# Rework of the first chunk's prologue: index source for the first gathers, PSUM buffers for the first layer-0 pass, and where and on which engine the first x0 rows are saved

A Trainium2 kernel in raw Bass, reviewed for correctness before it was run.

## The reference

~~~python
import numpy as np
import jax
import jax.numpy as jnp
def _softmax(x, axis=-1):
    return jax.nn.softmax(x, axis=axis)
def _gelu(x):
    return jax.nn.gelu(x, approximate=True)
def _silu(x):
    return jax.nn.silu(x)
def _sigmoid(x):
    return jax.nn.sigmoid(x)
def _layernorm(x, axis=-1, eps=1e-05):
    m = jnp.mean(x, axis=axis, keepdims=True)
    v = jnp.var(x, axis=axis, keepdims=True)
    return (x - m) / jnp.sqrt(v + eps)
def _scatter_add(tgt, idx, src, axis=0):
    return tgt.at[idx].add(src)
def _segment_sum(src, seg, n):
    return jax.ops.segment_sum(src, seg, n)
kernel_name = 'mk_dlrm_tower_d1_rec_r8_2dd2ba'
def setup_inputs(seed: int=0):
    np.random.seed(seed)
    _w = jnp.asarray
    def _rec_inputs():
        import jax
        import jax.numpy as jnp
        _tk = jax.random.key(seed)
        dense_ctx = jax.random.normal(jax.random.fold_in(_tk, 190), (512, 16), jnp.float32)
        ids = jnp.stack([jax.random.randint(jax.random.fold_in(_tk, 200 + f), (512,), 0, v, jnp.int32) for f, v in enumerate([1000, 1250, 125000, 1000, 1000, 1000, 1000, 125000, 1000, 12500, 12500, 12500, 1000, 1000, 1250, 125000, 1250, 1250, 1000, 12500, 125000, 12500, 1250, 125000, 125000, 125000, 1000, 1000, 1250, 1000, 1000, 1250])], axis=1)
        tbl_0 = 0.05 * jax.random.normal(jax.random.fold_in(_tk, 500 + 0), (1000, 16), jnp.float32)
        tbl_1 = 0.05 * jax.random.normal(jax.random.fold_in(_tk, 500 + 1), (1250, 16), jnp.float32)
        tbl_2 = 0.05 * jax.random.normal(jax.random.fold_in(_tk, 500 + 2), (125000, 16), jnp.float32)
        tbl_3 = 0.05 * jax.random.normal(jax.random.fold_in(_tk, 500 + 3), (1000, 16), jnp.float32)
        tbl_4 = 0.05 * jax.random.normal(jax.random.fold_in(_tk, 500 + 4), (1000, 16), jnp.float32)
        tbl_5 = 0.05 * jax.random.normal(jax.random.fold_in(_tk, 500 + 5), (1000, 16), jnp.float32)
        tbl_6 = 0.05 * jax.random.normal(jax.random.fold_in(_tk, 500 + 6), (1000, 16), jnp.float32)
        tbl_7 = 0.05 * jax.random.normal(jax.random.fold_in(_tk, 500 + 7), (125000, 16), jnp.float32)
        tbl_8 = 0.05 * jax.random.normal(jax.random.fold_in(_tk, 500 + 8), (1000, 16), jnp.float32)
        tbl_9 = 0.05 * jax.random.normal(jax.random.fold_in(_tk, 500 + 9), (12500, 16), jnp.float32)
        tbl_10 = 0.05 * jax.random.normal(jax.random.fold_in(_tk, 500 + 10), (12500, 16), jnp.float32)
        tbl_11 = 0.05 * jax.random.normal(jax.random.fold_in(_tk, 500 + 11), (12500, 16), jnp.float32)
        tbl_12 = 0.05 * jax.random.normal(jax.random.fold_in(_tk, 500 + 12), (1000, 16), jnp.float32)
        tbl_13 = 0.05 * jax.random.normal(jax.random.fold_in(_tk, 500 + 13), (1000, 16), jnp.float32)
        tbl_14 = 0.05 * jax.random.normal(jax.random.fold_in(_tk, 500 + 14), (1250, 16), jnp.float32)
        tbl_15 = 0.05 * jax.random.normal(jax.random.fold_in(_tk, 500 + 15), (125000, 16), jnp.float32)
        tbl_16 = 0.05 * jax.random.normal(jax.random.fold_in(_tk, 500 + 16), (1250, 16), jnp.float32)
        tbl_17 = 0.05 * jax.random.normal(jax.random.fold_in(_tk, 500 + 17), (1250, 16), jnp.float32)
        tbl_18 = 0.05 * jax.random.normal(jax.random.fold_in(_tk, 500 + 18), (1000, 16), jnp.float32)
        tbl_19 = 0.05 * jax.random.normal(jax.random.fold_in(_tk, 500 + 19), (12500, 16), jnp.float32)
        tbl_20 = 0.05 * jax.random.normal(jax.random.fold_in(_tk, 500 + 20), (125000, 16), jnp.float32)
        tbl_21 = 0.05 * jax.random.normal(jax.random.fold_in(_tk, 500 + 21), (12500, 16), jnp.float32)
        tbl_22 = 0.05 * jax.random.normal(jax.random.fold_in(_tk, 500 + 22), (1250, 16), jnp.float32)
        tbl_23 = 0.05 * jax.random.normal(jax.random.fold_in(_tk, 500 + 23), (125000, 16), jnp.float32)
        tbl_24 = 0.05 * jax.random.normal(jax.random.fold_in(_tk, 500 + 24), (125000, 16), jnp.float32)
        tbl_25 = 0.05 * jax.random.normal(jax.random.fold_in(_tk, 500 + 25), (125000, 16), jnp.float32)
        tbl_26 = 0.05 * jax.random.normal(jax.random.fold_in(_tk, 500 + 26), (1000, 16), jnp.float32)
        tbl_27 = 0.05 * jax.random.normal(jax.random.fold_in(_tk, 500 + 27), (1000, 16), jnp.float32)
        tbl_28 = 0.05 * jax.random.normal(jax.random.fold_in(_tk, 500 + 28), (1250, 16), jnp.float32)
        tbl_29 = 0.05 * jax.random.normal(jax.random.fold_in(_tk, 500 + 29), (1000, 16), jnp.float32)
        tbl_30 = 0.05 * jax.random.normal(jax.random.fold_in(_tk, 500 + 30), (1000, 16), jnp.float32)
        tbl_31 = 0.05 * jax.random.normal(jax.random.fold_in(_tk, 500 + 31), (1250, 16), jnp.float32)
        _rk = jax.random.fold_in(_tk, 7)
        W_top1 = 0.0693375 * jax.random.normal(jax.random.fold_in(_tk, 801), (208, 512), jnp.float32)
        W_top2 = 0.0441942 * jax.random.normal(jax.random.fold_in(_tk, 802), (512, 256), jnp.float32)
        W_top3 = 0.0625 * jax.random.normal(jax.random.fold_in(_tk, 803), (256, 1), jnp.float32)
        b_top1 = jnp.zeros((512,), jnp.float32)
        b_top2 = jnp.zeros((256,), jnp.float32)
        return (dense_ctx, ids, tbl_0, tbl_1, tbl_2, tbl_3, tbl_4, tbl_5, tbl_6, tbl_7, tbl_8, tbl_9, tbl_10, tbl_11, tbl_12, tbl_13, tbl_14, tbl_15, tbl_16, tbl_17, tbl_18, tbl_19, tbl_20, tbl_21, tbl_22, tbl_23, tbl_24, tbl_25, tbl_26, tbl_27, tbl_28, tbl_29, tbl_30, tbl_31, W_top1, b_top1, W_top2, b_top2, W_top3)
    dense_ctx, ids, tbl_0, tbl_1, tbl_2, tbl_3, tbl_4, tbl_5, tbl_6, tbl_7, tbl_8, tbl_9, tbl_10, tbl_11, tbl_12, tbl_13, tbl_14, tbl_15, tbl_16, tbl_17, tbl_18, tbl_19, tbl_20, tbl_21, tbl_22, tbl_23, tbl_24, tbl_25, tbl_26, tbl_27, tbl_28, tbl_29, tbl_30, tbl_31, W_top1, b_top1, W_top2, b_top2, W_top3 = _rec_inputs()
    def _L0_rec_setup():
        import jax, jax.numpy as jnp
        import numpy as np
        B, M, D = (2048, 32, 16)
        LAYERS = [64, 64, 64]
        key = jax.random.key(seed)
        ks = jax.random.split(key, 4)
        inp = {'embeddings': jax.random.normal(ks[0], (B, M, D), dtype=jnp.float32)}
        hk_1 = M
        for i, hk in enumerate(LAYERS):
            scale = (2.0 / (M * hk_1 + hk)) ** 0.5
            inp[f'W{i}'] = jax.random.normal(ks[i + 1], (M, hk_1, hk), dtype=jnp.float32) * scale
            hk_1 = hk
        return inp
    _L0_rec_all = _L0_rec_setup()
    _L0_rec_in = {k: v for k, v in _L0_rec_all.items() if k in ('W0', 'W1', 'W2')}
    del _L0_rec_all
    return {'dense_ctx': dense_ctx, 'ids': ids, 'tbl_0': tbl_0, 'tbl_1': tbl_1, 'tbl_2': tbl_2, 'tbl_3': tbl_3, 'tbl_4': tbl_4, 'tbl_5': tbl_5, 'tbl_6': tbl_6, 'tbl_7': tbl_7, 'tbl_8': tbl_8, 'tbl_9': tbl_9, 'tbl_10': tbl_10, 'tbl_11': tbl_11, 'tbl_12': tbl_12, 'tbl_13': tbl_13, 'tbl_14': tbl_14, 'tbl_15': tbl_15, 'tbl_16': tbl_16, 'tbl_17': tbl_17, 'tbl_18': tbl_18, 'tbl_19': tbl_19, 'tbl_20': tbl_20, 'tbl_21': tbl_21, 'tbl_22': tbl_22, 'tbl_23': tbl_23, 'tbl_24': tbl_24, 'tbl_25': tbl_25, 'tbl_26': tbl_26, 'tbl_27': tbl_27, 'tbl_28': tbl_28, 'tbl_29': tbl_29, 'tbl_30': tbl_30, 'tbl_31': tbl_31, 'W_top1': W_top1, 'b_top1': b_top1, 'W_top2': W_top2, 'b_top2': b_top2, 'W_top3': W_top3, 'L0_rec_W0': _L0_rec_in['W0'], 'L0_rec_W1': _L0_rec_in['W1'], 'L0_rec_W2': _L0_rec_in['W2']}
def reference(dense_ctx, ids, tbl_0, tbl_1, tbl_2, tbl_3, tbl_4, tbl_5, tbl_6, tbl_7, tbl_8, tbl_9, tbl_10, tbl_11, tbl_12, tbl_13, tbl_14, tbl_15, tbl_16, tbl_17, tbl_18, tbl_19, tbl_20, tbl_21, tbl_22, tbl_23, tbl_24, tbl_25, tbl_26, tbl_27, tbl_28, tbl_29, tbl_30, tbl_31, W_top1, b_top1, W_top2, b_top2, W_top3, L0_rec_W0, L0_rec_W1, L0_rec_W2):
    import jax
    import jax.numpy as jnp
    def _L0_rec_ref(embeddings, W0, W1, W2):
        import jax, jax.numpy as jnp
        import numpy as np
        B, M, D = (2048, 32, 16)
        LAYERS = [64, 64, 64]
        x0 = embeddings
        xk = x0
        outs = []
        for W in (W0, W1, W2):
            xk = jax.nn.relu(jnp.einsum('bmd,bhd,mhk->bkd', x0, xk, W))
            outs.append(jnp.sum(xk, axis=2))
        return jnp.concatenate(outs, axis=1)
    e = jnp.stack([tbl_0[ids[:, 0]], tbl_1[ids[:, 1]], tbl_2[ids[:, 2]], tbl_3[ids[:, 3]], tbl_4[ids[:, 4]], tbl_5[ids[:, 5]], tbl_6[ids[:, 6]], tbl_7[ids[:, 7]], tbl_8[ids[:, 8]], tbl_9[ids[:, 9]], tbl_10[ids[:, 10]], tbl_11[ids[:, 11]], tbl_12[ids[:, 12]], tbl_13[ids[:, 13]], tbl_14[ids[:, 14]], tbl_15[ids[:, 15]], tbl_16[ids[:, 16]], tbl_17[ids[:, 17]], tbl_18[ids[:, 18]], tbl_19[ids[:, 19]], tbl_20[ids[:, 20]], tbl_21[ids[:, 21]], tbl_22[ids[:, 22]], tbl_23[ids[:, 23]], tbl_24[ids[:, 24]], tbl_25[ids[:, 25]], tbl_26[ids[:, 26]], tbl_27[ids[:, 27]], tbl_28[ids[:, 28]], tbl_29[ids[:, 29]], tbl_30[ids[:, 30]], tbl_31[ids[:, 31]]], axis=1)
    z = _L0_rec_ref(e, L0_rec_W0, L0_rec_W1, L0_rec_W2)
    z = z.reshape(z.shape[0], -1)
    h = jnp.concatenate([z, dense_ctx], axis=1)
    h = jnp.maximum(h @ W_top1 + b_top1, 0.0)
    h = jnp.maximum(h @ W_top2 + b_top2, 0.0)
    y = h @ W_top3
    return y
_drawn_inputs = setup_inputs
def setup_inputs(seed=0):
    import zlib
    import numpy as np
    out = dict(_drawn_inputs(seed))
    spreads = {'b_top1': (0.0, 2.0), 'b_top2': (0.0, 0.8)}
    factors = {'tbl_0': 8.0,
     'tbl_1': 8.0,
     'tbl_2': 8.0,
     'tbl_3': 8.0,
     'tbl_4': 8.0,
     'tbl_5': 8.0,
     'tbl_6': 8.0,
     'tbl_7': 8.0,
     'tbl_8': 8.0,
     'tbl_9': 8.0,
     'tbl_10': 8.0,
     'tbl_11': 8.0,
     'tbl_12': 8.0,
     'tbl_13': 8.0,
     'tbl_14': 8.0,
     'tbl_15': 8.0,
     'tbl_16': 8.0,
     'tbl_17': 8.0,
     'tbl_18': 8.0,
     'tbl_19': 8.0,
     'tbl_20': 8.0,
     'tbl_21': 8.0,
     'tbl_22': 8.0,
     'tbl_23': 8.0,
     'tbl_24': 8.0,
     'tbl_25': 8.0,
     'tbl_26': 8.0,
     'tbl_27': 8.0,
     'tbl_28': 8.0,
     'tbl_29': 8.0,
     'tbl_30': 8.0,
     'tbl_31': 8.0,
     'L0_rec_W0': 3.468,
     'L0_rec_W1': 8.0,
     'L0_rec_W2': 8.0,
     'dense_ctx': 7.331}
    for name, (base, spread) in spreads.items():
        noise = np.random.default_rng([zlib.crc32(name.encode()), seed]).standard_normal(out[name].shape)
        drawn = base * np.exp(spread * noise) if base else spread * noise
        out[name] = jnp.asarray(drawn.astype(out[name].dtype))
    for name, factor in factors.items():
        out[name] = (out[name] * factor).astype(out[name].dtype)
    return out
~~~

## The kernel before

This version passed the check below.

~~~python
from contextlib import ExitStack
import concourse.bass as bass
from concourse import mybir
B, M, D, K = 512, 32, 16, 64
P = 128
NCH = B // P
GRP = 512
PAIR = 2 * GRP
COLS = P * D
NT0 = M // 2 // 4 + 1
NQ = NT0 - 1
NT = M * K // P
TG = 2
NG = NT // TG
AHEAD = 2
HOLD = 2
H1, H2 = 512, 256
RING_V = 5
RING_G = 2
RING_A = 2
class Plan:
    def __init__(self, phases, pool_tiles, gathers, l0_pair1, split, turn, spread, l0_pair0, sums):
        self.phases, self.pool_tiles = phases, pool_tiles
        self.gathers = gathers
        self.l0_pair1 = l0_pair1
        self.split, self.turn, self.spread = split, turn, spread
        self.l0_pair0 = l0_pair0
        self.sums = sums
        self.vector, self.pool = {}, {}
        v = g = 0
        for ph in phases:
            for t in range(NT):
                self.vector[ph, t], self.pool[ph, t] = v, g
                if self.by_pool(ph, t):
                    g += 1
                else:
                    v += 1
        self.vector_total, self.pool_total = v, g
    def by_pool(self, ph, t):
        return t in self.pool_tiles[ph]
    def vector_after(self, ph, t):
        return self.vector[ph, t] + (not self.by_pool(ph, t))
    def pool_after(self, ph, t):
        return self.pool[ph, t] + self.by_pool(ph, t)
WARM = 34
STEPS = (0, 12, 28, M)
EARLY = STEPS[1]
GATHERS_BEFORE = (6, 9)
BODY = Plan(phases=[(1, 0), (1, 1), (2, 0), (2, 1)],
            pool_tiles={(1, 0): (7, 13), (1, 1): (2, 5, 8, 11, 14), (2, 0): (2, 5, 8, 11, 14), (2, 1): (5, 11)},
            gathers={(1, 0): (9, 8), (1, 1): (0, 0, 0, 0, 0), (2, 0): (0, 0, 0, 0, 0)},
            l0_pair1=[((1, 0), t) for t in (0, 2, 4, 6, 8, 10)],
            split=[((1, 1), 11), ((1, 1), 14)], turn=((2, 0), 3), spread=[((2, 0), 9), ((2, 0), 11)],
            l0_pair0=[((2, 1), t) for t in (0, 2, 4, 6, 8, 10)],
            sums={((1, 0), 5): (0, 0), ((1, 1), 3): (0, 1), ((1, 1), 7): (1, 0), ((2, 0), 6): (1, 1),
                  ((2, 1), 6): (2, 0)})
FIRST = Plan(phases=BODY.phases,
             pool_tiles={(1, 0): (6, 11), (1, 1): (7, 10, 13), (2, 0): (1, 3, 5, 8, 10, 12, 14), (2, 1): (5, 11)},
             gathers={(1, 0): (2, 4), (1, 1): (11, 0, 0), (2, 0): (0,) * 7},
             l0_pair1=BODY.l0_pair1, split=BODY.split, turn=BODY.turn, spread=BODY.spread,
             l0_pair0=BODY.l0_pair0, sums=BODY.sums)
LAST = Plan(phases=BODY.phases,
            pool_tiles={(1, 0): (2, 5, 8, 11, 14), (1, 1): (2, 5, 8, 11, 14), (2, 0): (2, 5, 8, 11, 14),
                        (2, 1): (3, 6, 9, 12, 14)},
            gathers=None, l0_pair1=BODY.l0_pair1, split=[], turn=None, spread=[], l0_pair0=[], sums=BODY.sums)
SUM_BEFORE = ((1, 0), 3)
VN, GN = BODY.vector_total, BODY.pool_total
AN = 2 * NT0
assert VN % RING_V == 0 and GN % RING_G == 0 and AN % RING_A == 0
assert (FIRST.vector_total, FIRST.pool_total) == (VN, GN)
assert FIRST.phases[3] == BODY.phases[3] and FIRST.pool_tiles[2, 1] == BODY.pool_tiles[2, 1]
assert sum(sum(g) for g in FIRST.gathers.values()) == sum(sum(g) for g in BODY.gathers.values()) \
    == M - sum(GATHERS_BEFORE)
def cin_tower(nc, ids, tables, spread, w0, w0_t, w0_diag, w0_mh, w0_hm, w1, w2, w_top1, b_top1,
              w_top2, b_top2, w_top3, dense_t, out):
    f32, bf16, i32 = mybir.dt.float32, mybir.dt.bfloat16, mybir.dt.int32
    ALU, ACT, AX = mybir.AluOpType, mybir.ActivationFunctionType, mybir.AxisListType
    ctx = ExitStack()
    with ctx:
        def sb(name, shape, dt=f32):
            return ctx.enter_context(nc.sbuf_tensor(name, shape, dt))
        def ps(name, shape, dt=f32):
            return ctx.enter_context(nc.psum_tensor(name, shape, dt))
        def sem(name):
            return ctx.enter_context(nc.semaphore(name))
        x0_dram = nc.dram_tensor("x0_dram", (NCH, 2, M, PAIR), f32, kind="Internal").ap()
        x0b = sb("x0b", [P, 2, NT, PAIR])
        w1_sb = sb("w1_sb", [P, NT, K])
        w2_sb = sb("w2_sb", [P, NT, K])
        w0_sb = sb("w0_sb", [P, NT0, K])
        spread_sb = sb("spread_sb", [P, NT0 + 1, P], bf16)
        ids_all = sb("ids_all", [P, NCH, M], i32)
        ids_sb = sb("ids_sb", [P, M], i32)
        rows = sb("rows", [P, M, D])
        parts = sb("parts", [P, D, 4, M], bf16)
        parts_t = sb("parts_t", [P, COLS], bf16)
        x0_rows = sb("x0_rows", [2 * M, PAIR])
        x_pool = sb("x_pool", [P, 2, PAIR])
        z_v = sb("z_v", [P, RING_V, PAIR])
        z_g = sb("z_g", [P, RING_G, PAIR])
        z_a = sb("z_a", [P, RING_A, PAIR])
        x3 = sb("x3", [P, PAIR])
        features = sb("features", [P, 2, B])
        wt1_b = sb("wt1_b", [P, H1])
        b1_sb = sb("b1_sb", [P, H1 // P])
        b2_sb = sb("b2_sb", [P, H2 // P])
        d_part = x3[:, 0:P]
        early = x0b[:, 1, :, :].rearrange("p t c -> p (t c)")
        w0_all = early[0:M, 0:M * K]
        w0_all_t = early[0:M, M * K:2 * M * K]
        w0_sum = early[0:M, 2 * M * K:2 * M * K + K]
        w0_twice = early[0:M, 2 * M * K + K:2 * M * K + 2 * K]
        w0_add = early[:, 2 * M * K + 2 * K:2 * M * K + 2 * K + (NT0 - 1) * K].rearrange("p (t k) -> p t k", k=K)
        late = x0b[:, 0, :, :].rearrange("p t c -> p (t c)")
        wt1_a = late[:, 0:H1]
        wt2 = late[:, 3072:4096].rearrange("p (t n) -> p t n", n=H2)
        wt3 = late[:, 4096:4098]
        h1 = late[:, 5120:5120 + H1 // P * B].rearrange("p (t c) -> p t c", c=B)
        h2 = late[:, 7168:7168 + H2 // P * B].rearrange("p (t c) -> p t c", c=B)
        y_sb = late[:, 8192:8192 + P]
        acc = ps("acc", [P, 2, GRP])
        x_ps = ps("x_ps", [P, 2, PAIR])
        q_ps = ps("q_ps", [P, PAIR])
        turned = q_ps[:, :].bitcast(bf16)
        ids_in, ids_ready = sem("ids_in"), sem("ids_ready")
        consts_in, w0_in, w1_in, w2_in, top_in = (sem(n) for n in ("consts_in", "w0_in", "w1_in", "w2_in", "top_in"))
        zero_done, w0_step, w0_ready = sem("zero_done"), sem("w0_step"), sem("w0_ready")
        gathered = sem("gathered")
        part0_done, rest1_done, part1_done = sem("part0_done"), sem("rest1_done"), sem("part1_done")
        split_done = sem("split_done")
        turn_done, parts_t_done = sem("turn_done"), sem("parts_t_done")
        spread_done, x0_rows_done = sem("spread_done"), sem("x0_rows_done")
        x0_stored = [sem(f"x0_stored_{p}") for p in range(2)]
        x0b_in = [[sem(f"x0b_in_{p}_{g}") for g in range(NG)] for p in range(2)]
        q_ready = sem("q_ready")
        z_v_made, z_g_made, z_a_made = sem("z_v_made"), sem("z_g_made"), sem("z_a_made")
        z_v_free, z_g_free, z_a_free = sem("z_v_free"), sem("z_g_free"), sem("z_a_free")
        x_ps_done = [sem(f"x_ps_done_{p}") for p in range(2)]
        acts_out = [sem(f"acts_out_{p}") for p in range(2)]
        acts_free = [sem(f"acts_free_{p}") for p in range(2)]
        gathered_step = [sem(f"gathered_step_{i}") for i in range(2)]
        top_b_in, part2_early = sem("top_b_in"), sem("part2_early")
        turn_early, parts_t_early = sem("turn_early"), sem("parts_t_early")
        spread_early, x0_rows_early = sem("spread_early"), sem("x0_rows_early")
        early_stored = [sem(f"early_stored_{p}") for p in range(2)]
        parts_t_first = sem("parts_t_first")
        x_ps_half = sem("x_ps_half")
        d_part_done = sem("d_part_done")
        mlp_mm, mlp_act, y_done, y_out = sem("mlp_mm"), sem("mlp_act"), sem("y_done"), sem("y_out")
        sp_step, pool_step = sem("sp_step"), sem("pool_step")
        def q_buffer(pair, j):
            return q_ps[:, :] if j % 2 == 1 else x_ps[:, pair, :]
        def layer0_z(n, first):
            return z_v[:, n % NQ, :] if first else z_a[:, n % RING_A, :]
        def all_gathered(c):
            return 16 * M * (c + 1) - 16 * STEPS[2]
        def steps_at(hooks, ph, t):
            for at, step in hooks:
                if at == (ph, t):
                    step()
        block = ctx.enter_context(nc.Block())
        @block.sync
        def _(sp):
            def store(c, p, lo=0):
                sp.wait_ge(x0_rows_done, 2 * c + p + 1)
                sp.sem_inc(sp_step, 1)
                sp.dma_start(x0_dram[c, p, lo:M, :], x0_rows[M * p + lo:M * p + M, :]).then_inc(x0_stored[p], 16)
            def load(c, p, g):
                for t in range(TG * g, TG * (g + 1)):
                    src = x0_dram[c, p, 2 * t:2 * t + 2, :]
                    src = src.rearrange("m (o n) -> m o n", o=1).to_broadcast([2, K, PAIR])
                    sp.dma_start(x0b[:, p, t, :], src).then_inc(x0b_in[p][g], 16)
            def x0_round_trip(c):
                for p in range(2):
                    store(c, p)
                for p in range(2):
                    sp.wait_ge(x0_stored[p], 16 * (c + 1))
                    sp.sem_inc(sp_step, 1)
                    for g in range(NG):
                        at = (2, p), TG * g + TG - 1
                        sp.wait_ge(z_v_made, (c - 1) * VN + max(FIRST.vector_after(*at), BODY.vector_after(*at)))
                        sp.sem_inc(sp_step, 1)
                        sp.wait_ge(z_g_made, (c - 1) * GN + max(FIRST.pool_after(*at), BODY.pool_after(*at)))
                        sp.sem_inc(sp_step, 1)
                        load(c, p, g)
            sp.dma_start(ids_all[:, :, :], ids.rearrange("(c p) f -> p c f", p=P)).then_inc(ids_in, 16)
            for p in range(2):
                sp.wait_ge(x0_rows_early, p + 1)
                sp.dma_start(x0_dram[0, p, 0:EARLY, :], x0_rows[M * p:M * p + EARLY, :]).then_inc(early_stored[p], 16)
            early_groups = EARLY // 2 // TG
            order = [(p, g) for gs in (range(early_groups), range(early_groups, NG)) for p in range(2) for g in gs]
            for i, (p, g) in enumerate(order):
                if i == HOLD:
                    sp.wait_ge(gathered, all_gathered(0))
                if i == 2 * early_groups - 1:
                    store(0, 0, EARLY)
                if i == 2 * early_groups + 1:
                    store(0, 1, EARLY)
                if i >= AHEAD:
                    before_p, before_g = order[i - AHEAD]
                    sp.wait_ge(x0b_in[before_p][before_g], 16 * TG)
                if i == early_groups:
                    sp.wait_ge(w0_ready, 1)
                if g == 0:
                    sp.wait_ge(early_stored[p], 16)
                elif g == early_groups:
                    sp.wait_ge(x0_stored[p], 16)
                load(0, p, g)
            with sp.Fori(0, NCH - 1) as c:
                x0_round_trip(c + 1)
            sp.wait_ge(z_v_made, (NCH - 1) * VN + LAST.vector_after((2, 0), NT - 1))
            sp.wait_ge(z_g_made, (NCH - 1) * GN + LAST.pool_after((2, 0), NT - 1))
            sp.dma_start(wt1_a, w_top1[0:P, :]).then_inc(top_in, 16)
            sp.dma_start(wt2, w_top2.rearrange("(t p) n -> p t n", p=P)).then_inc(top_in, 16)
            sp.dma_start(wt3, w_top3).then_inc(top_in, 16)
            sp.wait_ge(y_done, 1)
            sp.dma_start(out.rearrange("(c b) o -> c (o b)", b=P), y_sb[0:P:P // NCH, :]).then_inc(y_out, 16)
            sp.wait_ge(y_out, 16)
        @block.gpsimd
        def _(pool):
            def start_gathers(c):
                if isinstance(c, int) and c == 0:
                    pool.wait_ge(ids_in, 16)
                    pool.tensor_copy(ids_sb[:, :], ids_all[:, 0, :]).then_inc(ids_ready, 1)
                    pool.wait_ge(ids_ready, 1)
                    return
                pool.wait_ge(gathered, all_gathered(c - 1))
                pool.tensor_copy(ids_sb[:, :], ids_all[:, bass.ds(c, 1), :].rearrange("p c f -> p (c f)"))\
                    .then_inc(ids_ready, 1)
                pool.wait_ge(ids_ready, c + 1)
                pool.sem_inc(pool_step, 1)
                pool.wait_ge(split_done, c)
                pool.sem_inc(pool_step, 1)
            def gather(f, done=gathered):
                pool.indirect_dma_start(rows[:, f, :], None, tables[f],
                                        bass.IndirectOffsetOnAxis(ids_sb[:, f:f + 1], 0)).then_inc(done, 16)
            def phase(ph, c, count, field, gathers=None):
                layer, p = ph
                for n, t in enumerate(count.pool_tiles[ph]):
                    for _ in range(gathers[n] if gathers else 0):
                        gather(field)
                        field += 1
                    if n == 0:
                        pool.wait_ge(acts_out[p], 3 * c + layer + p)
                    pool.wait_ge(x0b_in[p][t // TG], 16 * TG * (c + 1))
                    k = count.pool[ph, t]
                    pool.wait_ge(z_g_free, c * GN + k + 1)
                    pool.tensor_tensor(z_g[:, k % RING_G, :], x_pool[:, p, :], x0b[:, p, t, :],
                                       ALU.mult).then_inc(z_g_made, 1)
                return field
            def from_layer1(c, count, field):
                for ph in count.phases[:3]:
                    field = phase(ph, c, count, field, count.gathers and count.gathers[ph])
            start_gathers(0)
            for f in range(M):
                gather(f, gathered_step[0] if f < STEPS[1] else gathered_step[1] if f < STEPS[2] else gathered)
            start_gathers(1)
            for f in range(sum(GATHERS_BEFORE)):
                gather(f)
            from_layer1(0, FIRST, sum(GATHERS_BEFORE))
            with pool.Fori(1, NCH - 1) as c:
                start_gathers(c + 1)
                field = phase((2, 1), c - 1, BODY, 0, GATHERS_BEFORE)
                from_layer1(c, BODY, field)
            phase((2, 1), NCH - 2, BODY, 0)
            from_layer1(NCH - 1, LAST, 0)
            phase((2, 1), NCH - 1, LAST, 0)
        @block.scalar
        def _(act):
            act.dma_start(spread_sb[:, :, :], spread.rearrange("t k p -> k t p")).then_inc(consts_in, 16)
            act.dma_start(w0_sb[:, 0:NT0 - 1, :], w0_mh.rearrange("(t p) k -> p t k", p=P)).then_inc(w0_in, 16)
            act.dma_start(w0_add, w0_hm.rearrange("(t p) k -> p t k", p=P)).then_inc(w0_in, 16)
            act.dma_start(w0_all, w0.rearrange("m h k -> m (h k)")).then_inc(w0_in, 16)
            act.dma_start(w0_all_t, w0_t.rearrange("m h k -> m (h k)")).then_inc(w0_in, 16)
            act.dma_start(w0_twice, w0_diag).then_inc(w0_in, 16)
            act.dma_start(w1_sb[:, :, :], w1.rearrange("(t p) k -> p t k", p=P)).then_inc(w1_in, 16)
            act.dma_start(w2_sb[:, :, :], w2.rearrange("(t p) k -> p t k", p=P)).then_inc(w2_in, 16)
            act.wait_ge(zero_done, 4)
            act.dma_start(wt1_b[0:K + D, :], w_top1[P:3 * K + D, :]).then_inc(top_b_in, 16)
            act.dma_start(features[K:K + D, 1, :], dense_t).then_inc(top_b_in, 16)
            act.dma_start(b1_sb[:, :], b_top1).then_inc(consts_in, 16)
            act.dma_start(b2_sb[:, :], b_top2).then_inc(consts_in, 16)
            def part0(lo=0, hi=M):
                act.activation(parts[:, :, 0, lo:hi].rearrange("p d m -> p m d"), rows[:, lo:hi, :],
                               ACT.Copy).then_inc(part0_done, 1)
            def part1(lo=0, hi=M):
                act.activation(parts[:, :, 1, lo:hi].rearrange("p d m -> p m d"), rows[:, lo:hi, :],
                               ACT.Copy).then_inc(part1_done, 1)
            def turn(c, p):
                act.wait_ge(turn_done, 2 * c + p + 1)
                act.activation(parts_t[:, p * PAIR:(p + 1) * PAIR], turned[:, p * PAIR:(p + 1) * PAIR],
                               ACT.Copy).then_inc(parts_t_done, 1)
            def save_x0(c, p):
                act.wait_ge(spread_done, 2 * c + p + 1)
                act.activation(x0_rows[M * p:M * p + M, :], q_ps[0:M, :], ACT.Copy).then_inc(x0_rows_done, 1)
            def squares(c, p):
                first = isinstance(c, int) and (c, p) == (0, 0)
                for t in range(NT0):
                    n = p * NT0 + t
                    if not first:
                        act.wait_ge(z_a_free, c * AN + n + 1)
                    elif t == NQ:
                        act.wait_ge(z_a_free, RING_A + 1)
                    if t < NQ:
                        act.wait_ge(q_ready, (c * 2 + p) * NQ + t + 1)
                        act.activation(layer0_z(n, first), q_buffer(p, t), ACT.Square).then_inc(z_a_made, 1)
                    else:
                        act.wait_ge(x0_rows_done, 2 * c + p + 1)
                        act.activation(layer0_z(n, first)[0:M, :], x0_rows[M * p:M * p + M, :],
                                       ACT.Square).then_inc(z_a_made, 1)
            def evict(layer, p, c, count=None):
                if layer == 0:
                    act.wait_ge(z_a_free, RING_A + c * AN + (p + 1) * NT0)
                else:
                    act.wait_ge(z_v_free, RING_V + c * VN + count.vector_after((layer, p), NT - 1))
                def relu(dst, half, groups=(0, 1)):
                    for grp in groups:
                        last = act.activation(dst[half * K:(half + 1) * K, grp * GRP:(grp + 1) * GRP],
                                              acc[grp * K:(grp + 1) * K, p, :], ACT.Relu)
                    return last
                if isinstance(c, int) and (c, layer, p) == (0, 0, 0):
                    relu(x_ps[:, p, :], 0, [0])
                    relu(x_ps[:, p, :], 1, [0]).then_inc(x_ps_done[p], 1)
                    act.wait_ge(x_ps_half, 1)
                elif layer < 2:
                    relu(x_ps[:, p, :], 0)
                    relu(x_ps[:, p, :], 1).then_inc(x_ps_done[p], 1)
                act.wait_ge(acts_free[p], 3 * c + layer + 1)
                if layer < 2:
                    relu(x_pool[:, p, :], 0)
                    relu(x_pool[:, p, :], 1).then_inc(acts_out[p], 1)
                else:
                    relu(x3, p).then_inc(acts_out[p], 1)
            act.sem_inc(acts_out[1], 1)
            for i, done in enumerate((*gathered_step, gathered)):
                lo, hi = STEPS[i:i + 2]
                if i == 1:
                    act.wait_ge(turn_early, 1)
                act.wait_ge(done, 16 * (hi - lo))
                part0(lo, hi)
                act.wait_ge(rest1_done, i + 1)
                part1(lo, hi)
            turn(0, 0)
            squares(0, 0)
            evict(0, 0, 0)
            def next_split(c):
                act.wait_ge(gathered, all_gathered(c + 1))
                part0()
                act.wait_ge(rest1_done, c + 4)
                part1()
            def next_x0(c):
                turn(c + 1, 0)
                turn(c + 1, 1)
                save_x0(c + 1, 0)
                save_x0(c + 1, 1)
            def chunk(c, count, last):
                squares(c, 1)
                evict(0, 1, c)
                evict(1, 0, c, count)
                if not last:
                    next_split(c)
                evict(1, 1, c, count)
                if not last:
                    next_x0(c)
                evict(2, 0, c, count)
                if not last:
                    squares(c + 1, 0)
                    evict(0, 0, c + 1)
                evict(2, 1, c, count)
            chunk(0, FIRST, False)
            with act.Fori(1, NCH - 1) as c:
                chunk(c, BODY, False)
            chunk(NCH - 1, LAST, True)
            act.wait_ge(consts_in, 48)
            for n in range(H1 // P):
                act.wait_ge(mlp_mm, n + 1)
                act.activation(h1[:, n, :], x_ps[:, n // 2, (n % 2) * GRP:(n % 2 + 1) * GRP], ACT.Relu,
                               bias=b1_sb[:, n:n + 1]).then_inc(mlp_act, 1)
            for n in range(H2 // P):
                act.wait_ge(mlp_mm, H1 // P + n + 1)
                act.activation(h2[:, n, :], q_ps[:, n * GRP:(n + 1) * GRP], ACT.Relu,
                               bias=b2_sb[:, n:n + 1]).then_inc(mlp_act, 1)
            act.wait_ge(mlp_mm, (H1 + H2) // P + 1)
            act.activation(y_sb, acc[:, 0, 0:P], ACT.Copy).then_inc(y_done, 1)
        @block.vector
        def _(dve):
            dve.memset(parts[:, :, :, :], 0.0).then_inc(zero_done, 1)
            dve.memset(w0_sb[:, NQ, :], 0.0).then_inc(zero_done, 1)
            dve.memset(wt1_b[K:P, :], 0.0).then_inc(zero_done, 1)
            dve.memset(features[K:P, 1, :], 0.0).then_inc(zero_done, 1)
            for p in range(2):
                dve.sem_inc(acts_free[p], 1)
            dve.wait_ge(w0_in, 80)
            w0_pairs = w0_sb[:, 0:NT0 - 1, :]
            dve.tensor_tensor(w0_pairs, w0_pairs, w0_add, ALU.add).then_inc(w0_step, 1)
            dve.tensor_tensor(w0_all, w0_all, w0_all_t, ALU.add).then_inc(w0_step, 1)
            dve.wait_ge(w0_step, 2)
            dve.tensor_scalar(w0_pairs, w0_pairs, 0.5, None, ALU.mult).then_inc(w0_step, 1)
            dve.tensor_reduce(w0_sum, w0_all.rearrange("m (h k) -> m k h", k=K), AX.X, ALU.add).then_inc(w0_step, 1)
            dve.tensor_scalar(w0_twice, w0_twice, 2.0, None, ALU.mult).then_inc(w0_step, 1)
            dve.wait_ge(w0_step, 5)
            twice = w0_sb[P - M:P, NT0 - 2, :]
            dve.tensor_scalar(twice, twice, 0.5, None, ALU.mult).then_inc(w0_step, 1)
            dve.wait_ge(zero_done, 2)
            dve.scalar_tensor_tensor(w0_sb[0:M, NT0 - 1, :], w0_sum, -0.5, w0_twice, ALU.mult,
                                     ALU.add).then_inc(w0_step, 1)
            dve.wait_ge(w0_step, 7)
            dve.sem_inc(w0_ready, 1)
            def split1(n, lo=0, hi=M):
                dve.wait_ge(part0_done, n)
                dve.tensor_tensor(rows[:, lo:hi, :], rows[:, lo:hi, :],
                                  parts[:, :, 0, lo:hi].rearrange("p d m -> p m d"),
                                  ALU.subtract).then_inc(rest1_done, 1)
            def split2(n, lo=0, hi=M):
                dve.wait_ge(part1_done, n)
                return dve.tensor_tensor(parts[:, :, 2, lo:hi].rearrange("p d m -> p m d"), rows[:, lo:hi, :],
                                         parts[:, :, 1, lo:hi].rearrange("p d m -> p m d"), ALU.subtract)
            def sums(layer, p, c):
                n = 3 * c + layer
                dve.wait_ge(acts_out[p], n + 1 + p)
                half = slice(K, P) if layer == 1 else slice(0, K)
                src = x3[p * K:(p + 1) * K, :] if layer == 2 else x_pool[half, p, :]
                src = src.rearrange("p (d b) -> p b d", b=P)
                dst = features[half, layer // 2, bass.ds(c * P, P)]
                if p == 0:
                    dve.tensor_reduce(dst, src, AX.X, ALU.add).then_inc(acts_free[p], 1)
                    return
                if not (isinstance(n, int) and n == 0):
                    dve.wait_ge(d_part_done, n)
                dve.tensor_reduce(d_part[half, :], src, AX.X, ALU.add).then_inc(acts_free[p], 1)
                dve.wait_ge(acts_free[p], n + 2)
                dve.tensor_tensor(dst, dst, d_part[half, :], ALU.add).then_inc(d_part_done, 1)
            def chunk(c, count, first, last):
                hooks = [(at, lambda lp=lp: sums(*lp, c)) for at, lp in count.sums.items()]
                if not first:
                    hooks.append((SUM_BEFORE, lambda: sums(2, 1, c - 1)))
                if not last:
                    hooks += [(count.split[0], lambda: split1(c + 4)),
                              (count.split[1], lambda: split2(c + 4).then_inc(split_done, 1))]
                for ph in count.phases:
                    layer, p = ph
                    for t in range(NT):
                        steps_at(hooks, ph, t)
                        if count.by_pool(ph, t):
                            continue
                        k = count.vector[ph, t]
                        if t == 0:
                            dve.wait_ge(x_ps_done[p], 2 * c + layer)
                        if count.vector[ph, TG * (t // TG)] == k:
                            dve.wait_ge(x0b_in[p][t // TG], 16 * TG * (c + 1))
                        dve.wait_ge(z_v_free, c * VN + k + 1)
                        dve.tensor_tensor(z_v[:, k % RING_V, :], x_ps[:, p, :], x0b[:, p, t, :],
                                          ALU.mult).then_inc(z_v_made, 1)
            dve.wait_ge(zero_done, 1)
            split1(1, *STEPS[0:2])
            split2(1, *STEPS[0:2]).then_inc(part2_early, 1)
            dve.wait_ge(turn_early, 1)
            dve.tensor_copy(parts_t[:, :], turned).then_inc(parts_t_early, 1)
            for p in range(2):
                dve.wait_ge(spread_early, p + 1)
                dve.tensor_copy(x0_rows[M * p:M * p + M, :], x_ps[0:M, p, :]).then_inc(x0_rows_early, 1)
            split1(2, *STEPS[1:3])
            split2(2, *STEPS[1:3])
            split1(3, *STEPS[2:4])
            split2(3, *STEPS[2:4]).then_inc(split_done, 1)
            dve.wait_ge(turn_done, 2)
            dve.tensor_copy(parts_t[:, PAIR:COLS], turned[:, PAIR:COLS]).then_inc(parts_t_first, 1)
            for p in range(2):
                dve.wait_ge(early_stored[p], 16)
                dve.wait_ge(spread_done, p + 1)
                dve.tensor_copy(x0_rows[M * p:M * p + M, :], x_ps[0:M, 1, :]).then_inc(x0_rows_done, 1)
            dve.wait_ge(z_a_free, RING_A + NT0)
            for half in range(2):
                last = dve.tensor_scalar(x_ps[half * K:(half + 1) * K, 0, GRP:PAIR], acc[K:P, 0, :], 0.0, None,
                                         ALU.max)
            last.then_inc(x_ps_half, 1)
            dve.wait_ge(x_ps_half, 1)
            chunk(0, FIRST, True, False)
            with dve.Fori(1, NCH - 1) as c:
                chunk(c, BODY, False, False)
            chunk(NCH - 1, LAST, False, True)
            sums(2, 1, NCH - 1)
        @block.tensor
        def _(pe):
            pe.wait_ge(consts_in, 48)
            pe.wait_ge(zero_done, 2)
            ident = spread_sb[:, NT0, :]
            pe.sem_inc(z_v_free, RING_V)
            pe.sem_inc(z_g_free, RING_G)
            pe.sem_inc(z_a_free, RING_A)
            def turn_pair(p):
                for d in range(p * D // 2, (p + 1) * D // 2):
                    last = pe.transpose(turned[:, d * P:(d + 1) * P],
                                        parts[:, d, :, :].rearrange("p k m -> p (k m)"), ident)
                return last
            def turn_parts(c):
                pe.wait_ge(split_done, c + 1)
                for p in range(2):
                    turn_pair(p).then_inc(turn_done, 1)
            def spread_to(dst, j, p):
                for n in range(2):
                    cols = slice(p * PAIR + n * GRP, p * PAIR + (n + 1) * GRP)
                    last = pe.matmul(dst[:, n * GRP:(n + 1) * GRP], spread_sb[:, j, :], parts_t[:, cols],
                                     start=True, stop=True)
                return last
            def spread_x0(c, p):
                if p == 0:
                    pe.wait_ge(parts_t_done, 2 * c + 1)
                else:
                    pe.wait_ge(x0_rows_done, 2 * c + 1)
                spread_to(q_ps[:, :], NQ, p).then_inc(spread_done, 1)
            def multiply(w, z, p, start, stop):
                for grp in range(2):
                    last = pe.matmul(acc[grp * K:(grp + 1) * K, p, :], w, z[:, grp * GRP:(grp + 1) * GRP],
                                     start=start, stop=stop)
                return last
            def layer0_steps(c, p):
                def first():
                    if p == 0:
                        pe.wait_ge(x0_rows_done, 2 * (c + 1))
                    else:
                        pe.wait_ge(z_a_made, c * AN + NT0)
                    for j in range(2):
                        spread_to(q_buffer(p, j), j, p).then_inc(q_ready, 1)
                    pe.wait_ge(acts_out[p], 3 * c + 1 if p else 3 * c)
                in_first = isinstance(c, int) and (c, p) == (0, 0)
                def tile(t):
                    n = p * NT0 + t
                    pe.wait_ge(z_a_made, c * AN + n + 1)
                    if t + 2 < NQ:
                        spread_to(q_buffer(p, t + 2), t + 2, p).then_inc(q_ready, 1)
                    multiply(w0_sb[:, t, :], layer0_z(n, in_first), p, t == 0, t == NT0 - 1).then_inc(z_a_free, 1)
                return [first] + [lambda t=t: tile(t) for t in range(NT0)]
            def chunk(c, count, last):
                hooks = list(zip(count.l0_pair1, layer0_steps(c, 1)))
                if not last:
                    hooks += [(count.turn, lambda: turn_parts(c + 1)), (count.spread[0], lambda: spread_x0(c + 1, 0)),
                              (count.spread[1], lambda: spread_x0(c + 1, 1))]
                    hooks += zip(count.l0_pair0, layer0_steps(c + 1, 0))
                for ph in count.phases:
                    layer, p = ph
                    w = (w1_sb, w2_sb)[layer - 1]
                    for t in range(NT):
                        steps_at(hooks, ph, t)
                        if t == 0:
                            pe.wait_ge(acts_out[p], 3 * c + layer + p)
                        if count.by_pool(ph, t):
                            k = count.pool[ph, t]
                            pe.wait_ge(z_g_made, c * GN + k + 1)
                            z, used = z_g[:, k % RING_G, :], z_g_free
                        else:
                            k = count.vector[ph, t]
                            pe.wait_ge(z_v_made, c * VN + k + 1)
                            z, used = z_v[:, k % RING_V, :], z_v_free
                        multiply(w[:, t, :], z, p, t == 0, t == NT - 1).then_inc(used, 1)
            pe.wait_ge(part2_early, 1)
            turn_pair(0)
            turn_pair(1).then_inc(turn_early, 1)
            pe.wait_ge(parts_t_early, 1)
            for p in range(2):
                spread_to(x_ps[:, p, :], NQ, p).then_inc(spread_early, 1)
            pe.wait_ge(gathered_step[1], 16 * (STEPS[2] - STEPS[1]))
            for _ in range(WARM):
                pe.matmul(acc[:, 0, 0:P], ident, ident, start=True, stop=True)
            pe.wait_ge(x0_rows_early, 2)
            turn_parts(0)
            pe.wait_ge(parts_t_done, 1)
            spread_to(q_buffer(0, 0), 0, 0).then_inc(q_ready, 1)
            spread_to(x_ps[:, 1, :], NQ, 0).then_inc(spread_done, 1)
            pe.wait_ge(parts_t_first, 1)
            spread_to(q_buffer(0, 1), 1, 0).then_inc(q_ready, 1)
            pe.wait_ge(w0_ready, 1)
            for t, step in enumerate(layer0_steps(0, 0)[1:]):
                step()
                if t == 1:
                    pe.wait_ge(x0_rows_done, 1)
                    spread_to(x_ps[:, 1, :], NQ, 1).then_inc(spread_done, 1)
            pe.wait_ge(x0_rows_done, 2)
            pe.wait_ge(w1_in, 16)
            pe.wait_ge(w2_in, 16)
            chunk(0, FIRST, False)
            with pe.Fori(1, NCH - 1) as c:
                chunk(c, BODY, False)
            chunk(NCH - 1, LAST, True)
            def hidden1(n):
                return x_ps[:, n // 2, (n % 2) * GRP:(n % 2 + 1) * GRP]
            pe.wait_ge(top_in, 48)
            pe.wait_ge(top_b_in, 32)
            pe.wait_ge(d_part_done, 3 * NCH - 1)
            for n in range(H1 // P):
                pe.matmul(hidden1(n), wt1_a[:, n * P:(n + 1) * P], features[:, 0, :], start=True, stop=False)
            for done, cols in ((3 * NCH - 3, slice(0, B - P)), (3 * NCH, slice(B - P, B))):
                pe.wait_ge(d_part_done, done)
                for n in range(H1 // P):
                    last = pe.matmul(hidden1(n)[:, cols], wt1_b[:, n * P:(n + 1) * P], features[:, 1, cols],
                                     start=False, stop=cols.stop == B)
                    if cols.stop == B:
                        last.then_inc(mlp_mm, 1)
            for t in range(H1 // P):
                pe.wait_ge(mlp_act, t + 1)
                for n in range(H2 // P):
                    last = pe.matmul(q_ps[:, n * GRP:(n + 1) * GRP], wt2[:, t, n * P:(n + 1) * P], h1[:, t, :],
                                     start=(t == 0), stop=(t == H1 // P - 1))
                    if t == H1 // P - 1:
                        last.then_inc(mlp_mm, 1)
            pe.wait_ge(acts_out[0], 3 * NCH)
            for t in range(H2 // P):
                pe.wait_ge(mlp_act, H1 // P + t + 1)
                for c in range(NCH):
                    last = pe.matmul(acc[c * P // NCH:c * P // NCH + 1, 0, 0:P], wt3[:, t:t + 1],
                                     h2[:, t, c * P:(c + 1) * P], start=(t == 0), stop=(t == H2 // P - 1))
            last.then_inc(mlp_mm, 1)
def kernel(**inputs):
    import ml_dtypes
    import numpy as np
    import concourse.bacc as bacc
    from concourse.bass_utils import run_bass_kernel_spmd
    nc = bacc.Bacc("TRN2", target_bir_lowering=False, num_devices=1)
    arrays = {}
    def give(name, a):
        a = np.ascontiguousarray(a)
        arrays[name] = a
        return nc.dram_tensor(name, a.shape, mybir.dt.from_np(a.dtype), kind="ExternalInput").ap()
    row = np.arange(M * M // 2)
    m, h = row % M, (row % M + row // M + 1) % M
    part_field = np.arange(P)[:, None] % M
    spread = [(part_field == m[i:i + P]) + 1 * (part_field == h[i:i + P]) for i in range(0, len(row), P)]
    spread += [part_field == np.arange(P) % M, np.eye(P)]
    spread = np.stack(spread).astype(ml_dtypes.bfloat16)
    w0 = np.asarray(inputs["L0_rec_W0"])
    args = [
        give("ids", np.asarray(inputs["ids"])),
        [give(f"tbl_{f}", np.asarray(inputs[f"tbl_{f}"])) for f in range(M)],
        give("spread", spread),
        give("w0", w0),
        give("w0_t", w0.transpose(1, 0, 2)),
        give("w0_diag", w0[np.arange(M), np.arange(M)]),
        give("w0_mh", w0[m, h]),
        give("w0_hm", w0[h, m]),
        give("w1", np.asarray(inputs["L0_rec_W1"]).reshape(M * K, K)),
        give("w2", np.asarray(inputs["L0_rec_W2"]).reshape(M * K, K)),
        give("w_top1", np.asarray(inputs["W_top1"])),
        give("b_top1", np.asarray(inputs["b_top1"]).reshape(-1, P).T),
        give("w_top2", np.asarray(inputs["W_top2"])),
        give("b_top2", np.asarray(inputs["b_top2"]).reshape(-1, P).T),
        give("w_top3", np.asarray(inputs["W_top3"]).reshape(-1, P).T),
        give("dense_t", np.asarray(inputs["dense_ctx"]).T),
        nc.dram_tensor("y", (B, 1), mybir.dt.float32, kind="ExternalOutput").ap(),
    ]
    cin_tower(nc, *args)
    got = run_bass_kernel_spmd(nc, [arrays], core_ids=[0])
    return got.results[0]["y"]
~~~

## The change

The change shortens the start of the kernel, before the steady loop over chunks. The first 32 gathers take their indices straight from `ids_all`, so the copy into `ids_sb` is no longer needed before them. The first layer-0 pass spreads its four operand tiles over three PSUM buffers (`first_q`), letting the TensorEngine run further ahead of the squares. The x0 rows of pair 0 pass through the still idle `acc` banks, and those of pair 1 pass through `q_ps` and are saved by the ScalarEngine after its first eviction.

~~~diff
--- before.py
+++ after.py
@@ -149,8 +149,9 @@
         mlp_mm, mlp_act, y_done, y_out = sem("mlp_mm"), sem("mlp_act"), sem("y_done"), sem("y_out")
         sp_step, pool_step = sem("sp_step"), sem("pool_step")
         def q_buffer(pair, j):
             return q_ps[:, :] if j % 2 == 1 else x_ps[:, pair, :]
+        first_q = [x_ps[:, 0, :], q_ps[:, :], x_ps[:, 1, :], x_ps[:, 0, :]]
         def layer0_z(n, first):
             return z_v[:, n % NQ, :] if first else z_a[:, n % RING_A, :]
         def all_gathered(c):
             return 16 * M * (c + 1) - 16 * STEPS[2]
@@ -218,23 +219,18 @@
             sp.wait_ge(y_out, 16)
         @block.gpsimd
         def _(pool):
             def start_gathers(c):
-                if isinstance(c, int) and c == 0:
-                    pool.wait_ge(ids_in, 16)
-                    pool.tensor_copy(ids_sb[:, :], ids_all[:, 0, :]).then_inc(ids_ready, 1)
-                    pool.wait_ge(ids_ready, 1)
-                    return
                 pool.wait_ge(gathered, all_gathered(c - 1))
                 pool.tensor_copy(ids_sb[:, :], ids_all[:, bass.ds(c, 1), :].rearrange("p c f -> p (c f)"))\
                     .then_inc(ids_ready, 1)
-                pool.wait_ge(ids_ready, c + 1)
+                pool.wait_ge(ids_ready, c)
                 pool.sem_inc(pool_step, 1)
                 pool.wait_ge(split_done, c)
                 pool.sem_inc(pool_step, 1)
-            def gather(f, done=gathered):
+            def gather(f, done=gathered, src=ids_sb):
                 pool.indirect_dma_start(rows[:, f, :], None, tables[f],
-                                        bass.IndirectOffsetOnAxis(ids_sb[:, f:f + 1], 0)).then_inc(done, 16)
+                                        bass.IndirectOffsetOnAxis(src[:, f:f + 1], 0)).then_inc(done, 16)
             def phase(ph, c, count, field, gathers=None):
                 layer, p = ph
                 for n, t in enumerate(count.pool_tiles[ph]):
                     for _ in range(gathers[n] if gathers else 0):
@@ -250,11 +246,12 @@
                 return field
             def from_layer1(c, count, field):
                 for ph in count.phases[:3]:
                     field = phase(ph, c, count, field, count.gathers and count.gathers[ph])
-            start_gathers(0)
+            pool.wait_ge(ids_in, 16)
             for f in range(M):
-                gather(f, gathered_step[0] if f < STEPS[1] else gathered_step[1] if f < STEPS[2] else gathered)
+                gather(f, gathered_step[0] if f < STEPS[1] else gathered_step[1] if f < STEPS[2] else gathered,
+                       ids_all[:, 0, :])
             start_gathers(1)
             for f in range(sum(GATHERS_BEFORE)):
                 gather(f)
             from_layer1(0, FIRST, sum(GATHERS_BEFORE))
@@ -302,9 +299,10 @@
                     elif t == NQ:
                         act.wait_ge(z_a_free, RING_A + 1)
                     if t < NQ:
                         act.wait_ge(q_ready, (c * 2 + p) * NQ + t + 1)
-                        act.activation(layer0_z(n, first), q_buffer(p, t), ACT.Square).then_inc(z_a_made, 1)
+                        act.activation(layer0_z(n, first), first_q[t] if first else q_buffer(p, t),
+                                       ACT.Square).then_inc(z_a_made, 1)
                     else:
                         act.wait_ge(x0_rows_done, 2 * c + p + 1)
                         act.activation(layer0_z(n, first)[0:M, :], x0_rows[M * p:M * p + M, :],
                                        ACT.Square).then_inc(z_a_made, 1)
@@ -342,8 +340,10 @@
                 part1(lo, hi)
             turn(0, 0)
             squares(0, 0)
             evict(0, 0, 0)
+            act.wait_ge(early_stored[1], 16)
+            save_x0(0, 1)
             def next_split(c):
                 act.wait_ge(gathered, all_gathered(c + 1))
                 part0()
                 act.wait_ge(rest1_done, c + 4)
@@ -464,12 +464,11 @@
             split1(3, *STEPS[2:4])
             split2(3, *STEPS[2:4]).then_inc(split_done, 1)
             dve.wait_ge(turn_done, 2)
             dve.tensor_copy(parts_t[:, PAIR:COLS], turned[:, PAIR:COLS]).then_inc(parts_t_first, 1)
-            for p in range(2):
-                dve.wait_ge(early_stored[p], 16)
-                dve.wait_ge(spread_done, p + 1)
-                dve.tensor_copy(x0_rows[M * p:M * p + M, :], x_ps[0:M, 1, :]).then_inc(x0_rows_done, 1)
+            dve.wait_ge(early_stored[0], 16)
+            dve.wait_ge(spread_done, 1)
+            dve.tensor_copy(x0_rows[0:M, :], acc[0:M, :, :].rearrange("p n c -> p (n c)")).then_inc(x0_rows_done, 1)
             dve.wait_ge(z_a_free, RING_A + NT0)
             for half in range(2):
                 last = dve.tensor_scalar(x_ps[half * K:(half + 1) * K, 0, GRP:PAIR], acc[K:P, 0, :], 0.0, None,
                                          ALU.max)
@@ -522,15 +521,14 @@
                         pe.wait_ge(z_a_made, c * AN + NT0)
                     for j in range(2):
                         spread_to(q_buffer(p, j), j, p).then_inc(q_ready, 1)
                     pe.wait_ge(acts_out[p], 3 * c + 1 if p else 3 * c)
-                in_first = isinstance(c, int) and (c, p) == (0, 0)
                 def tile(t):
                     n = p * NT0 + t
                     pe.wait_ge(z_a_made, c * AN + n + 1)
                     if t + 2 < NQ:
                         spread_to(q_buffer(p, t + 2), t + 2, p).then_inc(q_ready, 1)
-                    multiply(w0_sb[:, t, :], layer0_z(n, in_first), p, t == 0, t == NT0 - 1).then_inc(z_a_free, 1)
+                    multiply(w0_sb[:, t, :], layer0_z(n, False), p, t == 0, t == NT0 - 1).then_inc(z_a_free, 1)
                 return [first] + [lambda t=t: tile(t) for t in range(NT0)]
             def chunk(c, count, last):
                 hooks = list(zip(count.l0_pair1, layer0_steps(c, 1)))
                 if not last:
@@ -564,18 +562,21 @@
                 pe.matmul(acc[:, 0, 0:P], ident, ident, start=True, stop=True)
             pe.wait_ge(x0_rows_early, 2)
             turn_parts(0)
             pe.wait_ge(parts_t_done, 1)
-            spread_to(q_buffer(0, 0), 0, 0).then_inc(q_ready, 1)
-            spread_to(x_ps[:, 1, :], NQ, 0).then_inc(spread_done, 1)
+            spread_to(first_q[0], 0, 0).then_inc(q_ready, 1)
+            spread_to(acc[:, :, :].rearrange("p n c -> p (n c)"), NQ, 0).then_inc(spread_done, 1)
             pe.wait_ge(parts_t_first, 1)
-            spread_to(q_buffer(0, 1), 1, 0).then_inc(q_ready, 1)
+            for j in (1, 2):
+                spread_to(first_q[j], j, 0).then_inc(q_ready, 1)
             pe.wait_ge(w0_ready, 1)
-            for t, step in enumerate(layer0_steps(0, 0)[1:]):
-                step()
-                if t == 1:
-                    pe.wait_ge(x0_rows_done, 1)
-                    spread_to(x_ps[:, 1, :], NQ, 1).then_inc(spread_done, 1)
+            pe.wait_ge(x0_rows_done, 1)
+            for t in range(NT0):
+                pe.wait_ge(z_a_made, t + 1)
+                multiply(w0_sb[:, t, :], layer0_z(t, True), 0, t == 0, t == NT0 - 1).then_inc(z_a_free, 1)
+                if t == 0:
+                    spread_to(first_q[3], 3, 0).then_inc(q_ready, 1)
+            spread_to(q_ps[:, :], NQ, 1).then_inc(spread_done, 1)
             pe.wait_ge(x0_rows_done, 2)
             pe.wait_ge(w1_in, 16)
             pe.wait_ge(w2_in, 16)
             chunk(0, FIRST, False)
~~~

## The check

The check is the build for the chip, then a run in the instruction-level simulator with its race detector on. The run must end, and the outputs must be finite and agree with the reference within bounds. The ways it can end:

A. it passes
B. a data race: two accesses to the same memory (SBUF, PSUM or DRAM) that nothing orders, a PSUM bank conflict among them
C. a semaphore race: a wait that different increments can meet, or an increment or clear that is not ordered with a wait and can change what the wait sees
D. deadlock or hang: instructions wait on each other for ever, whether the build finds the cycle, the simulator stops, or the run times out
E. NaN or inf turns up in an output or on the way
F. wrong values: finite, but they differ from the reference by more than the check allows
G. a read of memory that was never written or still holds another tile's data, or an access out of bounds
H. the build refuses the kernel: no space, an operand or instruction that the hardware rules do not allow, or a check of the builder such as low-precision accumulation
I. the chip stops the program with an error

## The review, before the run

**Gathers.** The first gathers read `ids_all[:, 0, :]` after `pool.wait_ge(ids_in, 16)`, and nothing writes `ids_all` again. `ids_sb` is first written in `start_gathers(1)`, where no earlier gather reads it. `ids_ready` now gets increments for c = 1, 2, 3 only. The wait became `pool.wait_ge(ids_ready, c)`, so 1, 2, 3 match. Reuse of `ids_sb` is still guarded by `gathered`, and reuse of `rows` by `split_done`. The index slice is still [128, 1] with a partition stride.

**`first_q` buffers.**
- Tile 0 goes to `x_ps[:, 0]`, tile 1 to `q_ps`, tile 2 to `x_ps[:, 1]`, tile 3 to `x_ps[:, 0]` again.
- Both halves of `x_ps` were read by the early copies; `pe.wait_ge(x0_rows_early, 2)` covers that.
- `q_ps` holds `turned`. ScalarE's read is covered by `parts_t_done`, VectorE's by `parts_t_first`; tile 1 is issued after both.
- Tile 3 is issued at t == 0, after `pe.wait_ge(z_a_made, t + 1)`, so the square of tile 0 has finished reading.
- `q_ready` reaches 1, then 3, then 4. ScalarE needs 1 to 4, and PE needs only the first square to release the fourth, so there is no cycle.

**Slots in `z_v`.** Tiles 0 to 3 use slots 0 to 3, and tile 4 reuses slot 0 after `z_a_free >= RING_A + 1` = 3, which is the first multiply. Rows 32 to 127 of that slot hold finite squares and meet zero weights. `z_a_free` ends at 7, the value that `evict(0, 0, 0)` and VectorE await. `tile` with `layer0_z(n, False)` now serves only later passes, which used that form already.

**`acc` as staging.** Only the warm-up matmuls on PE touched it earlier. The spread writes one bank per matmul with `start=True`. VectorE reads `acc[0:M]` after `spread_done >= 1`, and PE waits `x0_rows_done >= 1` before the first multiply overwrites bank 0. Bank 1 is written later still. The PSUM page of the Trainium skill forbids two engines on one bank and quadrant at once; these waits keep them apart.

**`q_ps` for pair 1.** PE writes it after the t = 4 step, hence after all five squares. ScalarE waits `spread_done >= 2`. PE waits `x0_rows_done >= 2` before `chunk(0)` reuses `q_ps`. `x_ps[:, 1]` is reused after `z_a_made >= 5`, so tile 2 has been read.

**`x0_rows`.** VectorE waits `early_stored[0]` and ScalarE `early_stored[1]`, so the early DMAs have read their rows. The later `store(0, 1, EARLY)` waits for count 2.

**Deadlock.** ScalarE's save depends on PE's loop, `x_ps_half`, and `early_stored[1]`. None of these needs SP's later loads. SP's wait at i == 7 is therefore met, and PE's wait for 2 comes after its own second `spread_done`.

**Evictions.** ScalarE and VectorE write `x_ps[:, 0]` after `z_a_free` reaches 7, which follows the square of tile 3. Reads of `acc` are split by partition halves as before.

**Least trusted place.** `x0_rows_done` now takes its first increment from VectorE and its second from ScalarE. SP's wait for 1 in `store(0, 0, EARLY)` may run after the second. ScalarE itself waits for 1 in `squares(0, 0)` at t == NQ before it saves, so the increments are totally ordered: the first is always VectorE's and the second always ScalarE's. Each wait has one possible satisfier. Totals stay at two per chunk.

**Numerics and shapes.** The same matrices and weights are used in the same tile order. `acc` flattens to 1024 contiguous columns, and the ScalarE Copy from `q_ps` is what later chunks already use.

Chances: A 90%, B 3%, C 3%, D 1%, E 0.5%, F 1%, G 0.5%, H 0.5%, I 0.5%.

Forecast: A

## The result

The version passed the check.

## Which parts matter

Each of these was run through the same check:

- the change without its part at lines 222 to 230 (from `if isinstance(c, int) and c == 0:`) of the kernel before: deadlocked ("DeadlockException: Deadlock detected! / simulate(): machine quiescent with 53 timeline(s) still parked — deadlock: /   core 0 I-1024: parked on SemWait { wait: SyncWait { sync_type: semaphore, id: 143, ant_name: Some("z_a_free"), wait_mode: sem_ge_imm, wait_value: Some(12), wait_reg: None }, receive_overhead_ns: 8 }")
- the change without its part at lines 468 to 526 (from `for p in range(2):`) of the kernel before: failed with a data race ("PsumBankConflict: PSUM bank conflict (core 0): DVE READ(x_ps) and the earlier PE WRITE(x_ps) both use PSUM bank 4, partitions 0-31, and nothing orders them: the earlier instruction is PE instruction #77 and engine DVE is only synchronized with PE instructions through #74. Two engines may not access one 2048-byte PSUM bank within the same 32-partition quadrant at the same time, reads included and whether or not their bytes overlap (here partitions 0-127 on PE and 0-31 on DVE): the bank is one single-ported RAM per partition and the hardware does not arbit")

## Why

**`ids_ready`.** The new prologue gathers from `ids_all[:, 0, :]` and never calls `start_gathers(0)`, so one increment of `ids_ready` is gone. The remaining calls are c = 1 before the loop and c = 2 and 3 in its two trips. `pool.wait_ge(ids_ready, c)` therefore meets counts 1, 2 and 3.

The run without lines 222 to 230 keeps `pool.wait_ge(ids_ready, c + 1)`, and it deadlocked. In code order, Pool reaches that wait in `start_gathers(1)`, before `from_layer1(0, FIRST, ...)`. It asks for 2 when only 1 increment has been made.

PE in `chunk(0)` reaches tile 6 of phase (1, 0), the first Pool tile of `FIRST`, and needs `z_g_made` at 1. The layer-0 tiles hooked at steps 8 and 10 come after it. By then `z_a_free` is 2 seeded + 5 first multiplies + 3 hooked ones = 10.

ScalarE, after `squares(0, 1)`, waits in `evict(0, 1, 0)` for `RING_A + c * AN + (p + 1) * NT0` = 2 + 0 + 10 = 12, the printed value. So ScalarE waits for PE, PE for Pool, and Pool for an increment that never comes. Only one parked instruction is printed, with no engine named; the chain comes from the code and fits it.

**Pair 0's staging in `acc`.** PE now writes pair 0's rows into `acc`, so VectorE's source had to move with that destination. The old place, `x_ps[:, 1, :]`, is `first_q[2]` and now takes tile 2 of the first pass. The run without lines 468 to 526 kept VectorE's old loop, which copies both pairs from `x_ps[0:M, 1, :]`, and it failed on PSUM bank 4.

The numbers fit. The transposes and matmuls up to the `spread_done` spread are 16 + 4 + 34 + 16 + 2 + 2 = 74, the last one VectorE had synchronized with. Tile 1 takes 75 and 76, and 77 is the first half of tile 2. If `acc` takes banks 0 and 1 and `x_ps` banks 2 to 5, that half is bank 4.

In the full change VectorE waits `spread_done` at 1 and reads `acc[0:M, :, :]`. PE passes `pe.wait_ge(x0_rows_done, 1)` before the first multiply overwrites bank 0 of it. Without that wait nothing would order that multiply after the VectorE read (not run).

**The other buffers of the first pass.** Tile 3 reuses `x_ps[:, 0, :]`. It is issued at t == 0, after `pe.wait_ge(z_a_made, t + 1)`, so the square of tile 0 has finished. Issued with tiles 1 and 2, it would overwrite data ScalarE may still be reading (not run).

Pair 1's spread into `q_ps` follows the whole loop, hence all five squares. `pe.wait_ge(x0_rows_done, 2)` holds `chunk(0)` off `q_ps` until ScalarE has saved it.

**Pair 1's rows in `x0_rows`.** `act.wait_ge(early_stored[1], 16)` keeps ScalarE from overwriting rows the early store is still reading. No other wait on ScalarE's path implies it, since VectorE now waits only for `early_stored[0]`. Dropping it would leave that overwrite unordered (not run). Placing `save_x0(0, 1)` before `squares(0, 0)` would stop both engines: ScalarE would wait for `spread_done` at 2 while PE waits for the first `z_a_made` (not run).

**Two engines on `x0_rows_done`.** VectorE makes the first increment and ScalarE the second. `squares(0, 0)` waits for 1 at `t == NQ` before ScalarE reaches its save, so the order is fixed.

**Not settled.** The first run shows that the `ids_ready` shift is needed. The second put back VectorE's whole old loop, pair 1's copy included; its report fits the pair 0 read, so it shows that this read could not stay where it was. The necessity of the other waits is read from the code. No timing is shown, so a shorter prologue is not established.

## On a chip

Nothing shown is a chip run, so the time saved is open. VectorE now reads both `acc` banks in one instruction, as its old read of `x_ps[0:M, 1, :]` also spanned two banks; "Advanced Engine Details and Errata" of the Trainium skill says trn2 allows reading several PSUM banks with one instruction, but no chip run of this kernel confirms it here.

## The review in hindsight

The forecast of A was right. Two steps decided it, and the runs agree with both.

The first was the count "`ids_ready` now gets increments for c = 1, 2, 3 only", set against the changed wait. With the old wait left in place, the kernel deadlocked.

The second was the paragraph on `acc` as staging, which named the write, the `spread_done` wait, the read and the `x0_rows_done` wait in turn. With VectorE's old loop left in place, a bank conflict was reported; that run did not test the waits themselves.

One link was left unsaid. The review listed that tile 2 goes to `x_ps[:, 1]` and, separately, that VectorE reads `acc`. It did not say that, with no wait for VectorE's copy before tile 2, the first rules out the old place for the second, which is the dependency the second run exposed. This does not affect the verdict.

Its least trusted place, the two incrementing engines of `x0_rows_done`, was closed by ScalarE's own wait in `squares(0, 0)`. The pass agrees with that.

## What to carry to other kernels

When a change removes one increment of a counted semaphore, recount every wait on it: here one missing increment with the old threshold stopped the kernel, and the printed wait was on a different semaphore from the one miscounted. When a staging buffer moves, move its reader with its writer and check what now fills the old place. Check PSUM by bank and quadrant rather than by address, as the PSUM page of the Trainium skill advises.
